# A change to a kernel

A Trainium2 kernel in raw Bass. Each change is traced through the code before it is run; then its result is given, and at the end why.

## The inputs

From the reference program:

~~~python
kernel_name = 'mk_adj_ffn_d2_adj_r2_2b304d'
~~~

The reference program's inputs, by name, type and shape:

~~~text
x: float32 [8192, 128]
adj: int32 [8192, 8192]
L0_gnn_W: float32 [128, 128]
L0_gnn_a: float32 [256, 1]
L0_ffn_W_gat: float32 [128, 16]
L0_ffn_att_src: float32 [4, 4]
L0_ffn_att_dst: float32 [4, 4]
L0_ffn_b_gat: float32 [16]
L0_ffn_ln_gamma: float32 [16]
L0_ffn_ln_beta: float32 [16]
L0_ffn_W1: float32 [4, 128, 256]
L0_ffn_b1: float32 [4, 256]
L0_ffn_W2: float32 [4, 256, 128]
L0_ffn_b2: float32 [4, 128]
L0_ffn_edge_index: int32 [2, 524288]
L1_gnn_W1: float32 [128, 128]
L1_gnn_b1: float32 [128]
L1_gnn_W2: float32 [128, 128]
L1_gnn_Ww: float32 [1, 128]
L1_gnn_bw: float32 [1]
L1_ffn_router_w: float32 [8, 128]
L1_ffn_w1: float32 [8, 341, 128]
L1_ffn_w2: float32 [8, 128, 341]
L1_ffn_w3: float32 [8, 341, 128]
~~~

## The kernel

This version passes the check below. Parts that the changes do not touch are left out, as marked.

~~~python
import math
from contextlib import ExitStack
import concourse.bass as bass
from concourse import mybir
ALU = mybir.AluOpType
ACT = mybir.ActivationFunctionType
AX = mybir.AxisListType
F32 = mybir.dt.float32
BF16 = mybir.dt.bfloat16
I32 = mybir.dt.int32
U16 = mybir.dt.uint16
U8 = mybir.dt.uint8
FP8 = mybir.dt.float8e4
P = 128
BANK = 512
# ... lines 16 to 19 left out
STEEP = 50.0
# ... lines 21 to 30 left out
class Phase:
# ... lines 32 to 41 left out
    def sbuf(self, name, shape, dtype=F32):
        return self.stack.enter_context(self.nc.sbuf_tensor(f"{self.tag}_{name}", shape, dtype))
    def psum(self, name, shape, dtype=F32):
        return self.stack.enter_context(self.nc.psum_tensor(f"{self.tag}_{name}", shape, dtype))
    def sem(self, name):
        sem = self.nc.alloc_semaphore(f"{self.tag}_{name}")
        self.taken.append(sem.num)
        return sem
    def sems(self, *names):
        return [self.sem(n) for n in names]
def norm_rows(nc, dve, step, X, Y, work, small, rsqrt_ready, sqrt_done, width):
    T = X.shape[1]
# ... lines 54 to 64 left out
def make_identity(nc, ident):
    with Phase(nc, "id") as ph:
        zeroed, made = ph.sems("zeroed", "made")
        with nc.Block() as block:
            @block.gpsimd
            def _(pool):
                nc.gpsimd.memset(ident[:], 0.0).then_inc(zeroed, 1)
                pool.wait_ge(zeroed, 1)
                nc.gpsimd.affine_select(out=ident[:], in_=ident[:], compare_op=ALU.not_equal, fill=1.0, base=0,
                                        pattern=[[-1, P]], channel_multiplier=1).then_inc(made, 1)
                pool.wait_ge(made, 1)
def project_l0(nc, ident, x, W, a, H, WD, work, srow, scol, dcol, low, levels):
    N, D = x.shape
    T = N // P
    G = T // 4
    with Phase(nc, "pj0") as ph:
        X = ph.sbuf("X", [P, T, D])
        XT = ph.sbuf("XT", [P, T, D])
        Wt = ph.sbuf("W", [P, D])
# ... lines 84 to 90 stand in the diff
        diag = ph.sbuf("diag", [2, 2])
        ones = ph.sbuf("ones", [2, P])
        lev = ph.sbuf("lev", [1, 1])
        ext_ok, ext_turned, diag_ok, all_ok = ph.sems("ext_ok", "ext_turned", "diag_ok", "all_ok")
# ... lines 95 to 101 stand in the diff
            def _(sp):
                sp.dma_start(Wt[:], W).then_inc(w_in, 16)
                sp.dma_start(Wlast[:], W[D - 1:D, :].to_broadcast([P, D])).then_inc(last_in, 16)
# ... lines 105 to 110 left out
            def _(dve):
                step = Chain(dve, dve_step)
                dve.wait_ge(last_in, 16)
# ... lines 114 to 116 left out
                dve.wait_ge(x_in, 64)
                norm_rows(nc, dve, step, X, H, work, small, var_ok, sqrt_ok, D)
                nc.vector.tensor_copy(small[:, 2, 0:1], small[:, 1, 0:1]).then_inc(xn_ok, 1)
# ... lines 120 to 127 stand in the diff
                step(nc.vector.memset(H[:, :, D - 1], 1.0))
# ... lines 129 to 134 stand in the diff
                step(nc.vector.tensor_scalar(ext[:, 1:2], ext[:, 1:2], -1.0, None, ALU.mult))
                step(nc.vector.memset(ones[:], 1.0))
                dve.sem_inc(ext_ok, 1)
# ... lines 138 to 142 left out
                step(nc.vector.tensor_scalar(low[:], ext[:, 0:1], -REACH, None, ALU.add))
                step(nc.vector.tensor_tensor(lev[:], ext[0:1, 0:1], ext[0:1, 1:2], ALU.add))
                step(nc.vector.tensor_scalar(lev[:], lev[:], 1.0, 1.0 / REACH, ALU.add, ALU.mult))
                step(nc.vector.tensor_scalar(lev[:], lev[:], 1.0, float(MOST_LEVELS), ALU.add, ALU.min))
                step(nc.vector.tensor_copy(levels[:], lev[:]))
            @block.scalar
# ... lines 149 to 157 stand in the diff
                nc.tensor.transpose(PS[:, 7, 0:D], Wt[:], ident[:]).then_inc(wt_ok, 1)
                pe.wait_ge(wt_out, 1)
                nc.tensor.matmul(PS[:, 7, 128:130], WT[:], a2[:], start=True, stop=True).then_inc(wa_ok, 1)
                pe.wait_ge(xn_ok, 1)
                pe.wait_ge(wa_out, 1)
                for g in range(G):
                    if g >= 2:
                        pe.wait_ge(xt_out, g - 1)
# ... lines 166 to 178 stand in the diff
                nc.tensor.matmul(PS[:, 7, P:P + 2], ones[:], diag[:], start=True, stop=True).then_inc(all_ok, 1)
def project_edges(nc, ident, x, X, W_gat, att_src, att_dst, XT, tab):
    N, D = x.shape
    T = N // P
    G = T // 4
    HE = W_gat.shape[1]
    NH, NE = att_src.shape
    with Phase(nc, "pj1") as ph:
# ... lines 187 to 193 left out
        PS = ph.psum("ps", [P, 4, BANK])
        x_in, w_in, neg_ok, exp_ok, var_ok, sqrt_ok, dve_step, y_ok = ph.sems(
            "x_in", "w_in", "neg_ok", "exp_ok", "var_ok", "sqrt_ok", "dve_step", "y_ok")
        xt_ok, xt_out, h_ok, tab_ok, tab_out = ph.sems("xt_ok", "xt_out", "h_ok", "tab_ok", "tab_out")
        with nc.Block() as block:
            @block.sync
            def _(sp):
                sp.dma_start(Y[:], x.rearrange("(t p) d -> p t d", p=P)).then_inc(x_in, 16)
                sp.dma_start(Wg[:], W_gat).then_inc(w_in, 16)
                for k, v in enumerate((att_src, att_dst)):
                    sp.dma_start(att[:, k, :], v.rearrange("(o h) e -> o (h e)", o=1).to_broadcast([P, HE])).then_inc(w_in, 16)
# ... lines 205 to 208 left out
            def _(dve):
# ... lines 210 to 217 left out
                for g in range(G):
                    if g % 2:
                        dve.wait_ge(xt_ok, g + 1)
                        nc.vector.tensor_copy(XT[:, 4 * g:4 * g + 4, :], PS[:, g % 2, :].rearrange("p (t d) -> p t d", t=4)).then_inc(xt_out, 1)
                dve.wait_ge(h_ok, 1)
# ... lines 223 to 232 left out
            def _(act):
# ... lines 234 to 237 left out
                for g in range(0, G, 2):
                    act.wait_ge(xt_ok, g + 1)
                    nc.scalar.copy(XT[:, 4 * g:4 * g + 4, :], PS[:, g % 2, :].rearrange("p (t d) -> p t d", t=4)).then_inc(exp_ok, 1)
            @block.tensor
            def _(pe):
                pe.wait_ge(y_ok, 1)
                pe.wait_ge(w_in, 48)
                def turned(g):
                    if g % 2:
                        pe.wait_ge(xt_out, g // 2 + 1)
# ... lines 248 to 254 left out
                for g in range(G):
# ... lines 256 to 259 left out
                    ins.then_inc(xt_ok, 1)
# ... lines 261 to 264 left out
                project(G - 1).then_inc(h_ok, 1)
def split_rows(nc, step, pos, rows_per, inv_rows, neg_rows, gap, q_int, rest, flip, q_out, idx_out):
    step(nc.vector.tensor_scalar(q_int, pos, inv_rows, None, ALU.mult))
    step(nc.vector.scalar_tensor_tensor(out=rest, in0=q_int, scalar=neg_rows, in1=pos, op0=ALU.mult, op1=ALU.add))
    step(nc.vector.scalar_tensor_tensor(out=flip, in0=rest, scalar=0.0, in1=q_int, op0=ALU.is_lt, op1=ALU.subtract))
    step(nc.vector.scalar_tensor_tensor(out=q_out, in0=rest, scalar=rows_per, in1=flip, op0=ALU.is_ge, op1=ALU.subtract))
    return nc.vector.scalar_tensor_tensor(out=idx_out, in0=q_out, scalar=gap, in1=pos, op0=ALU.mult, op1=ALU.add)
def sort_edges(nc, ident, edge_index, N, rec, plan, self_idx, self_rec, ctl, endi, endq, cont, repeat):
    E = edge_index.shape[1]
    CE = E // P
# ... lines 275 to 282 left out
    with Phase(nc, "sort") as ph:
# ... lines 284 to 289 left out
        before = ph.sbuf("before", [P, P])
# ... lines 291 to 296 left out
        with Phase(nc, "pack") as pk:
            src = pk.sbuf("src", [P, CE], I32)
            V = pk.sbuf("V", [P, CE])
            plain = pk.sbuf("plain", [P, CE])
            S = [pk.sbuf(f"S{k}", [P, CE], I32) for k in range(2)]
# ... lines 302 to 308 left out
            e_in, made, z_ok, step_p, dve_step, cnt_ok, tot_ok, fill_ok, fill_out = pk.sems(
# ... lines 310 to 522 left out
        with Phase(nc, "place") as pp:
# ... lines 524 to 542 left out
            passed, end_step, plan_ok, plan_out = pp.sems("passed", "end_step", "plan_ok", "plan_out")
# ... lines 544 to 636 left out
def scatter_records(nc, pool, ph, rec, plan, self_idx, self_rec, ctl):
# ... lines 638 to 643 left out
    ahead_in, copied, passed = ph.sem("ahead_in"), ph.sem("part_copied"), ph.sem("scat_passed")
# ... lines 645 to 648 left out
        pool.indirect_dma_start(rec, bass.IndirectOffsetOnAxis(ap=self_idx[:, f:f + 1], axis=0),
                                self_rec[:, f, :], None).then_inc(scat[f], 16)
# ... lines 651 to 678 left out
    T = score.shape[1]
# ... lines 680 to 691 left out
def gate_nodes(nc, ident, rec, tab, runs, carry, ctl, endi, endq, cont, repeat, b_gat, ln_gamma, ln_beta, gates):
    N, TW = tab.shape
# ... lines 694 to 697 left out
    S = NH + HE
# ... lines 699 to 703 left out
    with Phase(nc, "gat") as ph:
        state = ph.sbuf("state", [P, W])
        lastd = ph.sbuf("lastd", [P, 1])
        with Phase(nc, "runs") as pr:
# ... lines 708 to 723 left out
            passed, fill_ok, fill_out = pr.sems("passed", "fill_ok", "fill_out")
# ... lines 725 to 728 left out
            with nc.Block() as block:
# ... lines 730 to 765 left out
                def _(dve):
# ... lines 767 to 782 left out
                    with dve.Fori(0, pairs) as i:
                        step = LoopSteps(dve, dve_step, START + i * (2 * STEPS))
                        now = step.now
# ... lines 786 to 829 left out
                def _(act):
                    pairs = act.value_load(ctl[0:1, 1:2], min_val=1, max_val=LMAX // (2 * CK) - 1)
                    stored = act.snap(pairs * 16 + 1)
# ... lines 833 to 843 left out
        CE = ph.sbuf("CE", [P, NF, 2 * S])
        with Phase(nc, "carry") as pc:
            ends = pc.sbuf("ends", [P, 3, S])
            turned = pc.sbuf("turned", [S, 3, P])
            pen = pc.sbuf("pen", [S, P])
            MC = pc.sbuf("MC", [S, P + 1])
            VC = pc.sbuf("VC", [S, P + 1])
# ... lines 851 to 855 left out
            with nc.Block() as block:
                @block.vector
                def _(dve):
# ... lines 859 to 879 left out
                    nc.vector.tensor_tensor_scan(VC[:, 1:P + 1], ex[:, 1, :], ex[:, 0, :], 0.0, ALU.mult, ALU.add).then_inc(handed_ok, 1)
# ... lines 881 to 887 left out
                def _(pe):
# ... lines 889 to 894 left out
                    nc.tensor.transpose(PS[:, 1, S:2 * S], VC[:, 0:P], ident[0:S, 0:S]).then_inc(back_ok, 1)
# ... lines 896 to 901 left out
                def _(pool):
                    for f in range(NF):
                        pool.indirect_dma_start(RE[:, f, :], None, runs, bass.IndirectOffsetOnAxis(ap=endi[:, f:f + 1], axis=0)).then_inc(run_in, 16)
                    pool.wait_ge(carry_out, 16)
                    for f in range(NF):
                        pool.indirect_dma_start(CE[:, f, :], None, carry, bass.IndirectOffsetOnAxis(ap=endq[:, f:f + 1], axis=0)).then_inc(carry_in, 16)
                    pool.wait_ge(run_in, 16 * NF)
                    pool.wait_ge(carry_in, 16 * NF)
        with Phase(nc, "node") as pn:
# ... lines 911 to 928 left out
            par_in, dve_step, ex_ok, exp_ok, var_ok, sqrt_ok, top_ok, top_exp, gates_ok, gates_out = pn.sems(
                "par_in", "dve_step", "ex_ok", "exp_ok", "var_ok", "sqrt_ok", "top_ok", "top_exp", "gates_ok", "gates_out")
            with nc.Block() as block:
                @block.sync
                def _(sp):
                    for k, v in enumerate((b_gat, ln_gamma, ln_beta)):
                        sp.dma_start(par[:, k, :], v.rearrange("(o c) -> o c", o=1).to_broadcast([P, HE])).then_inc(par_in, 16)
                    sp.dma_start(lastrow[:], tab[N - 1:N, :].to_broadcast([P, TW])).then_inc(same_in, 16)
# ... lines 937 to 941 left out
                def _(dve):
# ... lines 943 to 947 left out
                    def row(k):
                        return par[:, k, :].unsqueeze(1).to_broadcast([P, NF, HE])
# ... lines 950 to 1001 left out
class LoopSteps:
# ... lines 1003 to 1008 left out
    def now(self, ins):
        self.eng.wait_ge(self.sem, self(ins))
def attend_leaky(nc, adj, adjT, H, WD, srow, scol, dcol, low, levels, prop, ident, beside):
    D = prop.shape[2]
    T = prop.shape[1] - 4
    N = T * P
    D1 = D + 1
    RT = 4
    R = RT * P
    NB = N // R
# ... lines 1019 to 1037 stand in the diff
        enough = ph.sbuf("enough", [P, T + RT])
        todo = ph.sbuf("todo", [P, T + RT])
        agg = ph.sbuf("agg", [P, R])
        res = ph.sbuf("res", [P, RT, D1])
        st = ph.sbuf("st", [P, 3, RT])
# ... lines 1043 to 1062 stand in the diff
            with eng.Fori(0, n) as l:
                if level_start is not None:
                    level_start(l)
                with eng.Fori(0, NB) as i:
                    body(l, i, l * NB + i, l * (NB + 1) + i)
                if level_end is not None:
                    level_end(l)
            return n
        with nc.Block() as block:
            @block.gpsimd
            def _(pool):
# ... lines 1074 to 1125 stand in the diff
                for b in range(NAT):
                    act.sem_inc(stored[b], 16)
                n = nested(act, level_start, body, lambda l: lift(l * NB + NB, l * (NB + 1) + NB))
                all_stored = act.snap(n * (16 * NB * C // NAT) + 16)
                for b in range(NAT):
                    act.wait_ge(stored[b], all_stored)
                    act.sem_inc(passed, 1)
            @block.vector
            def _(dve):
                def level_start(l):
                    step = LoopSteps(dve, dve_step, START + l * (AT_LEVEL + (NB + 1) * IN_BODY))
                    step.now(nc.vector.tensor_scalar(ev[:], dcol[:], low[:, 0:1], REACH, ALU.subtract, ALU.min))
                    step.now(nc.vector.tensor_scalar(fe[:, 0, :], ev[:], -FLAT, None, ALU.max))
                    step.now(nc.vector.tensor_tensor(flat[:], fe[:, 0, :], fe[:, 1, :], ALU.subtract))
                    step.now(nc.vector.tensor_copy(fe[:, 1, :], fe[:, 0, :]))
                    dve.sem_inc(ev_ok, 1)
                    step.now(nc.vector.tensor_scalar(enough[:, RT:], scol[:], low[:, 0:1], STEEP, ALU.add, ALU.is_ge))
                    step(nc.vector.tensor_scalar(enough[:, RT:], enough[:, RT:], 0.5 * math.exp(0.99 * STEEP), 5e-7, ALU.mult, ALU.max))
# ... lines 1144 to 1150 stand in the diff
                    dve.wait_ge(projected, e + 2)
                    step.now(nc.vector.tensor_copy(res[:].rearrange("p (b s) c -> p b s c", b=2), RES[:, :, :, 0:D1]))
                    dve.sem_inc(res_out, 1)
                    step(nc.vector.tensor_scalar(st[:, 1, :], res[:, :, D], 1e-30, None, ALU.max))
                    step.now(nc.vector.tensor_tensor(st[:, 0, :], res[:, :, D], enough[:, rows], ALU.is_gt))
                    step.now(nc.vector.tensor_tensor(st[:, 0, :], st[:, 0, :], todo[:, rows], ALU.mult))
                    step(nc.vector.tensor_tensor(todo[:, rows], todo[:, rows], st[:, 0, :], ALU.subtract))
                    step.now(nc.vector.reciprocal(st[:, 2, :], st[:, 1, :]))
# ... lines 1159 to 1187 stand in the diff
                    finish(step, l * (NB + 1) + NB, slice(T, T + RT))
                    nc.vector.tensor_scalar(low[:], low[:], -REACH, None, ALU.add).then_inc(low_ok, 1)
                    dve.wait_ge(low_ok, l + 1)
# ... lines 1191 to 1197 stand in the diff
                dve.sem_inc(res_out, 1)
                nc.vector.memset(fe[:], 0.0)
                step = LoopSteps(dve, dve_step)
                step(nc.vector.memset(todo[:], 1.0))
                step.now(nc.vector.memset(prop[:], 0.0))
                dve.wait_ge(sum_ok, 1)
                nc.vector.tensor_scalar(agg[:, 0:P], OUT[:, 0:P], 1.0 / N, None, ALU.mult).then_inc(sum_out, 1)
                dve.wait_ge(mean_ok, 1)
                nc.vector.tensor_copy(mean[:], RES[:, 0, 0, 0:D]).then_inc(mean_out, 1)
                n = nested(dve, level_start, body, level_end)
                with dve.Fori(0, T) as t:
                    row = prop[:, bass.ds(t + RT, 1), :].rearrange("p a d -> p (a d)")
# ... lines 1210 to 1231 stand in the diff
                    for t in range(RT):
# ... lines 1233 to 1248 stand in the diff
                    ins = nc.tensor.matmul(OUT[:, 0:P], H[:, k, :], one[:], start=(k == 0), stop=(k == T - 1))
                ins.then_inc(sum_ok, 1)
# ... lines 1251 to 1260 stand in the diff
    G = T // 4
    HID = W1.shape[0]
    with Phase(nc, "pj2") as ph:
# ... lines 1264 to 1267 left out
        bias = ph.sbuf("bias", [P, 3])
        c12 = ph.sbuf("c12", [D, 2])
        small = ph.sbuf("small", [P, 3, T])
        scol = ph.sbuf("scol", [P, T])
# ... lines 1272 to 1276 left out
        PS = ph.psum("ps", [P, 5, BANK])
        w_in, rep_ok, c_ok, c_out, var_ok, sqrt_ok, dve_step, h_ok, t_ok, t_out, d_ok = ph.sems(
            "w_in", "rep_ok", "c_ok", "c_out", "var_ok", "sqrt_ok", "dve_step", "h_ok", "t_ok", "t_out", "d_ok")
        ext_ok, turned_ok, diag_ok, all_ok, u_ok = ph.sems("ext_ok", "turned_ok", "diag_ok", "all_ok", "u_ok")
        with nc.Block() as block:
            @block.sync
            def _(sp):
# ... lines 1284 to 1286 left out
                sp.dma_start(bias[:, 0:1], b1.rearrange("(h o) -> h o", o=1)).then_inc(w_in, 16)
                sp.dma_start(bias[:, 1:2], bw.rearrange("(o c) -> o c", o=1).to_broadcast([P, 1])).then_inc(w_in, 16)
            @block.vector
            def _(dve):
                step = Chain(dve, dve_step)
                dve.wait_ge(w_in, 80)
                nc.vector.tensor_copy(wrep[:], wcol[:].to_broadcast([HID, P])).then_inc(rep_ok, 1)
# ... lines 1294 to 1297 left out
                dve.sem_inc(h_ok, 1)
                for g in range(G):
                    dve.wait_ge(t_ok, g + 1)
                    if g >= 2:
                        dve.wait_ge(d_ok, g - 1)
                    nc.vector.tensor_copy(FT[g % 2][:], PS[:, g % 2, :].rearrange("p (t d) -> p t d", d=D)).then_inc(t_out, 1)
                dve.wait_ge(d_ok, G)
# ... lines 1305 to 1332 left out
            def _(pe):
# ... lines 1334 to 1336 left out
                nc.tensor.matmul(PS[:, 3, 2:3], wrep[:], bias[:, 0:1], start=True, stop=True).then_inc(c_ok, 1)
                pe.wait_ge(c_out, 1)
                pe.wait_ge(h_ok, 1)
                for g in range(G + 1):
# ... lines 1341 to 1346 left out
                    if g:
# ... lines 1348 to 1351 left out
                        ins.then_inc(d_ok, 1)
# ... lines 1353 to 1356 left out
def attend_levels(nc, adjT, F, row_w, dcol, low, levels, prop, anyrow, ident):
    T, D = F.shape[1], F.shape[2]
    N = T * P
    D1 = D + 1
    QT = adjT.shape[3] // P
    JB = 8
    C = T // JB
    NQ = T // QT
    HQ = T // 4
    NBUF = 4
    GB = 2
    assert NQ % GB == 0 and C % NBUF == 0
    with Phase(nc, "at1") as ph:
# ... lines 1370 to 1376 left out
        OUT = ph.psum("out", [P, GB, QT, BANK])
        used, fin, dve_step, ev_ok, exp_ok, left_ok, part_ok, split_ok, passed = ph.sems(
            "used", "fin", "dve_step", "ev_ok", "exp_ok", "left_ok", "part_ok", "split_ok", "passed")
        in_b = [ph.sem(f"in{b}") for b in range(NBUF)]
# ... lines 1381 to 1383 left out
        def nested(eng, level_start, body):
            n = eng.value_load(levels[0:1, 0:1], min_val=1, max_val=MOST_LEVELS)
            with eng.Fori(0, n) as l:
                if level_start is not None:
                    level_start(l)
                with eng.Fori(0, NQ // GB) as i:
                    body(l, i, l * (NQ // GB) + i)
        with nc.Block() as block:
            @block.sync
            def _(sp):
                def body(l, i, q):
                    for g in range(GB):
                        for c in range(C):
                            k = g * C + c
                            sp.wait_ge(used, q * (GB * C) + k + 1)
                            sp.sem_inc(passed, 1)
                            sp.dma_start(MB[c % NBUF][:], adjT[i * GB + g, :, c * JB:(c + 1) * JB, :]).then_inc(in_b[c % NBUF], 16)
                nested(sp, None, body)
            @block.tensor
            def _(pe):
                def body(l, i, q):
                    for g in range(GB):
                        for c in range(C):
                            k = g * C + c
                            pe.wait_ge(in_b[c % NBUF], q * (16 * GB * C // NBUF) + 16 * (k // NBUF + 1))
                            pe.sem_inc(passed, 1)
                            if c == 0:
                                for x in range(QT):
                                    pe.wait_ge(fin, q * (GB * QT) + g * QT + x + 1)
                                pe.sem_inc(passed, 1)
# ... lines 1414 to 1419 left out
                        pe.sem_inc(passed, 1)
                pe.sem_inc(used, NBUF)
                nested(pe, lambda l: (pe.wait_ge(split_ok, l + 1), pe.sem_inc(passed, 1)), body)
            @block.scalar
            def _(act):
                def level_start(l):
                    act.wait_ge(ev_ok, l + 1)
                    nc.scalar.activation(ev[:], ev[:], ACT.Exp).then_inc(exp_ok, 1)
                    for h in range(4):
                        for k in range(2):
                            act.wait_ge(left_ok, l * 8 + 2 * h + k + 1)
                            nc.scalar.activation(parts[:, h * HQ:(h + 1) * HQ, k, :], left[h % 2][:], ACT.Copy).then_inc(part_ok, 1)
# ... lines 1432 to 1435 left out
            def _(dve):
                def level_start(l):
                    step = LoopSteps(dve, dve_step, START + l * (AT_LEVEL + NQ // GB * IN_BODY))
                    step.now(nc.vector.tensor_scalar(ev[:], dcol[:], low[:, 0:1], LEVEL, ALU.subtract, ALU.min))
                    step.now(nc.vector.tensor_scalar(low[:], low[:], -LEVEL, None, ALU.add))
                    dve.sem_inc(ev_ok, 1)
                    dve.wait_ge(exp_ok, l + 1)
                    step.now(nc.vector.tensor_scalar(ev[:], ev[:], 1.0 / BYTE_ONE, None, ALU.mult))
                    for h in range(4):
                        ts = slice(h * HQ, (h + 1) * HQ)
                        e = ev[:, ts]
                        step(nc.vector.tensor_copy(left[h % 2][:, :, D], e))
                        step.now(nc.vector.tensor_tensor(left[h % 2][:, :, 0:D], F[:, ts, :], e.unsqueeze(2).to_broadcast([P, HQ, D]), ALU.mult))
                        for k in range(2):
                            dve.sem_inc(left_ok, 1)
                            dve.wait_ge(part_ok, l * 8 + 2 * h + k + 1)
                            step.now(nc.vector.tensor_tensor(left[h % 2][:], left[h % 2][:], parts[:, ts, k, :], ALU.subtract))
                        ins = nc.vector.tensor_copy(parts[:, ts, 2, :], left[h % 2][:])
                    ins.then_inc(split_ok, 1)
                def finish(step, i, q, g, x):
# ... lines 1456 to 1467 left out
                    row = prop[:, t, :].rearrange("p a d -> p (a d)")
                    step.now(nc.vector.scalar_tensor_tensor(out=row, in0=res[:, 1, 0:D], scalar=st[:, 3:4], in1=row, op0=ALU.mult, op1=ALU.add))
                def body(l, i, q):
# ... lines 1471 to 1481 left out
def route_l1(nc, ident, X, F, anyrow, router_w, w1, w2, w3, XT, G, up, gate, down):
    T, D = X.shape[1], X.shape[2]
# ... lines 1484 to 1487 left out
    with Phase(nc, "rt") as ph:
# ... lines 1489 to 1499 left out
        PS = ph.psum("ps", [P, 7, BANK])
        w_in, var_ok, sqrt_ok, dve_step, y_ok, t_ok, t_out, l_ok, ex_ok, exp_ok = ph.sems(
            "w_in", "var_ok", "sqrt_ok", "dve_step", "y_ok", "t_ok", "t_out", "l_ok", "ex_ok", "exp_ok")
        r_ok, r_out, turned, up_out, gate_out, down_out = ph.sems("r_ok", "r_out", "turned", "up_out", "gate_out", "down_out")
# ... lines 1504 to 1589 left out
def experts(nc, tag, X, XT, G, hidden, up, down, gate=None, b1=None, b2=None, gates=None, out=None):
    T, D = X.shape[1], X.shape[2]
# ... lines 1592 to 1598 left out
    with Phase(nc, tag) as ph:
# ... lines 1600 to 1606 left out
        in_ok, one_ok, h_ok, silu_ok, hid_ok, y_ok, y_used, x_out = ph.sems(
# ... lines 1608 to 1610 left out
        with nc.Block() as block:
# ... lines 1612 to 1625 left out
            def _(pe):
                def hidden_part(g, e, k):
# ... lines 1628 to 1633 left out
                    ins.then_inc(h_ok, 1)
# ... lines 1635 to 1659 left out
            def _(act):
                if gate is None:
                    act.dma_start(G[:], gates.rearrange("(t p) e -> p t e", p=P)).then_inc(gates_in, 16)
                    act.wait_ge(in_ok, 16 * n_in)
                with act.Fori(0, NG) as g:
                    for e in range(NE):
                        for k, (o, n) in enumerate(parts):
                            u = e * K + k
                            act.wait_ge(h_ok, g * U + u + 1)
                            if gate is None:
                                nc.scalar.activation(HH[e % 2][k][0:n, :], HP[0:n, u % 2, 0, :], ACT.Gelu,
                                                     bias=b1col[0:n, e, k:k + 1]).then_inc(hid_ok, 1)
# ... lines 1672 to 1674 left out
            def _(dve):
# ... lines 1676 to 1680 left out
                def add(g, e, gx, ex):
# ... lines 1682 to 1684 left out
                    for q in range(GT):
                        t = bass.ds(gx * GT + q, 1)
                        xt = X[:, t, :].rearrange("p a d -> p (a d)")
                        ins = nc.vector.scalar_tensor_tensor(out=xt, in0=YP[:, ex % 2, q * D:(q + 1) * D],
# ... lines 1689 to 1715 left out
def graph_network(nc, x, adj, L0_gnn_W, L0_gnn_a, L0_ffn_W_gat, L0_ffn_att_src, L0_ffn_att_dst, L0_ffn_b_gat,
# ... lines 1717 to 1719 left out
    N, D = x.shape
    T = N // P
# ... lines 1722 to 1725 left out
    LMAX = (-(-(L0_ffn_edge_index.shape[1] + N) // (P * CHUNK)) + 1) * CHUNK
    def dram(name, shape, dtype=F32):
        return nc.dram_tensor(name, shape, dtype).ap()
    adjT = dram("adjT", (T // 4, P, T, 4 * P), U8)
    rec = dram("rec", (P * LMAX, 2), I32)
    plan = dram("plan", (P, L0_ffn_edge_index.shape[1] // P + 16, 3), I32)
    tab = dram("tab", (N, HE + 2 * NH))
# ... lines 1733 to 1738 stand in the diff
        repeat = top.sbuf("repeat", [P, T])
        endi = top.sbuf("endi", [P, T], I32)
        endq = top.sbuf("endq", [P, T], I32)
        cont = top.sbuf("cont", [P, T])
# ... lines 1743 to 1745 left out
        sort_edges(nc, ident, L0_ffn_edge_index, N, rec, plan, self_idx, self_rec, ctl, endi, endq, cont, repeat)
        wide = top.sbuf("X", [P, T + 4, D])
        X = wide[:, 4:, :]
# ... lines 1749 to 1755 stand in the diff
            levels = ph.sbuf("levels", [1, 1], I32)
            project_l0(nc, ident, x, L0_gnn_W, L0_gnn_a, H, WD, X, srow, scol, dcol, low, levels)
            attend_leaky(nc, adj, adjT, H, WD, srow, scol, dcol, low, levels, wide, ident,
                         beside=lambda pool, at: scatter_records(nc, pool, at, rec, plan, self_idx, self_rec, ctl))
        with Phase(nc, "f0") as ph:
            XT = ph.sbuf("XT", [P, T, D])
# ... lines 1762 to 1764 left out
            G = ph.sbuf("G", [P, T, NE0])
# ... lines 1766 to 1771 left out
        XT = top.sbuf("XT", [P, T, D])
        with Phase(nc, "g1") as ph:
            row_w = ph.sbuf("row_w", [P, T])
            dcol = ph.sbuf("dcol", [P, T])
            low = ph.sbuf("low", [P, 1])
# ... lines 1777 to 1779 left out
        G = top.sbuf("G", [P, T, NE1])
# ... lines 1781 to 1800 left out
~~~

## The check

Each version is built for the chip and then run in the instruction-level simulator with its race detector on. The run must end, and the outputs must be finite and agree with the reference within bounds. A version can fail by a data race, a semaphore race, a deadlock, NaN or inf, wrong values, a read of memory that it has not written, or a refusal by the build. The simulator fills memory that was never written with NaN and refuses most reads of bytes that still belong to an earlier tile. The race detector takes semaphore waits and drains, with what follows from them, as order. Queue order serves between TensorE's matmuls and transposes, except in the row-tile case below; on another engine it does not order a compute instruction's write after an earlier compute instruction's read, whatever the distance. It also counts as data races, when nothing orders them, two engines on one PSUM bank and 32-partition quadrant, reads included; two matmuls from different row tiles of one tiling mode into one bank and quadrant; and two Pool instructions in which different Q7 cores both read or both write the same 16 partitions, the cores being counted from each operand's start partition. A wait on an engine's compute instruction covers its earlier compute instructions. Most reads of SBUF or PSUM bytes last written under another tensor's name are refused, padding included.

## Change 1, to the kernel above

~~~diff
--- before.py
+++ after.py
@@ -84,7 +84,7 @@
         WT = ph.sbuf("WT", [P, D])
         a2 = ph.sbuf("a2", [P, 2])
         wa = ph.sbuf("wa", [P, 2])
-        wd = ph.sbuf("wd", [P, P])
+        srows = ph.sbuf("srows", [T, P])
         small = ph.sbuf("small", [P, 3, T])
         ext = ph.sbuf("ext", [P, 2])
         ext2 = ph.sbuf("ext2", [2, 1])
@@ -95,7 +95,8 @@
         PS = ph.psum("ps", [P, 8, BANK])
         x_in, w_in, var_ok, sqrt_ok, dve_step, xn_ok, wt_ok, wt_out, wa_ok, wa_out = ph.sems(
             "x_in", "w_in", "var_ok", "sqrt_ok", "dve_step", "xn_ok", "wt_ok", "wt_out", "wa_ok", "wa_out")
-        xt_ok, xt_out, d_ok, d_out, last_in = ph.sems("xt_ok", "xt_out", "d_ok", "d_out", "last_in")
+        xt_ok, xt_out, d_ok, last_in = ph.sems("xt_ok", "xt_out", "d_ok", "last_in")
+        scol_ok, s_turned, s_rows, s_out = ph.sems("scol_ok", "s_turned", "s_rows", "s_out")
         Wlast = ph.sbuf("Wlast", [P, D])
         with nc.Block() as block:
             @block.sync
@@ -120,8 +121,7 @@
                 dve.wait_ge(wt_ok, 1)
                 nc.vector.tensor_copy(WT[:], PS[:, 7, 0:D]).then_inc(wt_out, 1)
                 dve.wait_ge(wa_ok, 1)
-                step(nc.vector.tensor_copy(wa[:], PS[:, 7, 128:130]))
-                nc.vector.tensor_copy(wd[:], wa[:, 0:1].to_broadcast([P, P])).then_inc(wa_out, 1)
+                nc.vector.tensor_copy(wa[:], PS[:, 7, 128:130]).then_inc(wa_out, 1)
                 for g in range(G):
                     dve.wait_ge(xt_ok, g + 1)
                     nc.vector.tensor_copy(XT[:, 4 * g:4 * g + 4, :], PS[:, g % 2, :].rearrange("p (t d) -> p t d", t=4)).then_inc(xt_out, 1)
@@ -129,6 +129,7 @@
                 dve.wait_ge(d_ok, G)
                 both = PS[:, 6, 0:2 * T].rearrange("p (t k) -> p t k", k=2)
                 step(nc.vector.tensor_copy(scol[:], both[:, :, 0]))
+                dve.sem_inc(scol_ok, 1)
                 step(nc.vector.tensor_copy(dcol[:], both[:, :, 1]))
                 step(nc.vector.tensor_reduce(ext[:, 0:1], dcol[:], AX.X, ALU.max))
                 step(nc.vector.tensor_reduce(ext[:, 1:2], dcol[:], AX.X, ALU.min))
@@ -149,9 +150,12 @@
             def _(act):
                 act.wait_ge(var_ok, 1)
                 nc.scalar.activation(small[:, 1, :], small[:, 2, :], ACT.Sqrt).then_inc(sqrt_ok, 1)
-                for g in range(G):
-                    act.wait_ge(d_ok, g + 1)
-                    nc.scalar.copy(srow[:, BANK * g:BANK * g + BANK], PS[:, 4 + g % 2, :]).then_inc(d_out, 1)
+                act.wait_ge(s_turned, 1)
+                nc.scalar.copy(srows[:], PS[0:T, 5, 0:P]).then_inc(s_rows, 1)
+                act.wait_ge(s_rows, 1)
+                act.dma_start(srow[0:N, :].rearrange("(t p) o -> t (p o)", p=P), srows[:]).then_inc(s_out, 16)
+                act.dma_start(srow[N:, :].rearrange("(t p) o -> t (p o)", p=P), srows[0:4, :]).then_inc(s_out, 16)
+                act.wait_ge(s_out, 32)
             @block.tensor
             def _(pe):
                 pe.wait_ge(w_in, 48)
@@ -166,13 +170,12 @@
                     for k in range(4):
                         ins = nc.tensor.transpose(PS[:, g % 2, k * P:(k + 1) * P], H[:, 4 * g + k, :], ident[:])
                     ins.then_inc(xt_ok, 1)
-                    if g >= 2:
-                        pe.wait_ge(d_out, g - 1)
                     pe.wait_ge(xt_out, g + 1)
                     for k in range(4):
-                        nc.tensor.matmul(PS[:, 6, 2 * (4 * g + k):2 * (4 * g + k) + 2], XT[:, 4 * g + k, :], wa[:], start=True, stop=True)
-                    ins = nc.tensor.matmul(PS[:, 4 + g % 2, :], wd[:], XT[:, 4 * g:4 * g + 4, :], start=True, stop=True)
+                        ins = nc.tensor.matmul(PS[:, 6, 2 * (4 * g + k):2 * (4 * g + k) + 2], XT[:, 4 * g + k, :], wa[:], start=True, stop=True)
                     ins.then_inc(d_ok, 1)
+                pe.wait_ge(scol_ok, 1)
+                nc.tensor.transpose(PS[0:T, 5, 0:P], scol[:], ident[:]).then_inc(s_turned, 1)
                 pe.wait_ge(ext_ok, 1)
                 nc.tensor.transpose(PS[0:2, 7, 0:P], ext[:], ident[:]).then_inc(ext_turned, 1)
                 pe.wait_ge(diag_ok, 1)
@@ -1019,19 +1022,29 @@
     JB = CW // P
     C = T // JB
     LAG = 3
+    PROJECT = 4
     NBUF = 4
     NAT = 2
-    TURN_BACK = 6
-    assert C % NBUF == 0 and T % 2 == 0
+    V = T // 2
+    VC = JB // 2
+    ON_ACT = (1, 4, 6)
+    assert C % NBUF == 0 and V % 8 == 0
+    def copies(v):
+        act = (v + 1) // 8 * len(ON_ACT) + sum(k <= v % 8 for k in ON_ACT) if (v + 1) % 8 else (v + 1) // 8 * len(ON_ACT)
+        return act, v + 1 - act
+    def copier(v):
+        return 0 if v % 8 in ON_ACT else 1
+    PER_BLOCK = copies(V - 1)
     with Phase(nc, "at0") as ph:
         AD = [ph.sbuf(f"adj{b}", [P, RT, CW], I32) for b in range(NBUF)]
         AT = [ph.sbuf(f"turned{b}", [P, JB, R], U8) for b in range(NAT)]
-        RL = [ph.sbuf(f"rl{b}", [P, R]) for b in range(NBUF)]
-        PT = [ph.sbuf(f"pt{b}", [P, R]) for b in range(NBUF)]
+        RL = [ph.sbuf(f"rl{b}", [P, 2, R]) for b in range(NBUF)]
+        PT = [ph.sbuf(f"pt{b}", [P, 2, R]) for b in range(NBUF)]
         flat = ph.sbuf("flat", [P, T])
         fe = ph.sbuf("fe", [P, 2, T])
         steep = ph.sbuf("steep", [P, T])
         ev = ph.sbuf("ev", [P, T])
+        qs = ph.sbuf("qs", [P, R])
         qraw = ph.sbuf("qraw", [P, R])
         qrow = ph.sbuf("qrow", [P, R])
         less = ph.sbuf("less", [P, 1])
@@ -1043,20 +1056,19 @@
         mean = ph.sbuf("mean", [P, D])
         one = ph.sbuf("one", [P, P])
         identS = ph.sbuf("identS", [P, P], BF16)
-        TP = [ph.psum(f"tp{b}", [P, R]) for b in range(NBUF)]
+        TP = [ph.psum(f"tp{b}", [P, 2, R]) for b in range(2)]
         OUT = ph.psum("out", [P, R])
         RES = ph.psum("resp", [P, 2, 2, 256])
         start_ok, sum_ok, sum_out, mean_ok, mean_out, dve_step, passed = ph.sems(
             "start_ok", "sum_ok", "sum_out", "mean_ok", "mean_out", "dve_step", "passed")
         turned, relud, made, mult, agg_out, projected, res_out, ev_ok, exp_ok, q_ok, q_out = ph.sems(
             "turned", "relud", "made", "mult", "agg_out", "projected", "res_out", "ev_ok", "exp_ok", "q_ok", "q_out")
-        h_ok, low_ok = ph.sems("h_ok", "low_ok")
+        h_ok, low_ok, s_in = ph.sems("h_ok", "low_ok", "s_in")
         copied = [ph.sem("copied_act"), ph.sem("copied_dve")]
         in_b = [ph.sem(f"in{b}") for b in range(NBUF)]
         stored = [ph.sem(f"stored{b}") for b in range(NAT)]
         adj_t = adj.rearrange("(q t p) (c w) -> q c t p w", p=P, t=RT, w=CW)
         bits = [AD[b][:].rearrange("p t w -> p (t w)").bitcast(FP8).rearrange("p (t w k) -> p t w k", t=RT, k=4) for b in range(NBUF)]
-        RAHEAD = 2
         START, AT_LEVEL, IN_BODY = 2, 8, 9
         def nested(eng, level_start, body, level_end):
             n = eng.value_load(levels[0:1, 0:1], min_val=1, max_val=MOST_LEVELS)
@@ -1074,52 +1086,63 @@
                 beside(pool, ph)
             @block.sync
             def _(sp):
+                def row(i):
+                    return srow[bass.ds(i * R, R), :].rearrange("(o c) k -> o (c k)", o=1).to_broadcast([P, R])
+                def level_start(l):
+                    sp.wait_ge(q_ok, l * (NB + 1) + 1)
+                    sp.sem_inc(passed, 1)
+                    sp.dma_start(qs[:], row(0)).then_inc(s_in, 16)
                 def body(l, i, q, e):
                     for c in range(C):
-                        sp.wait_ge(turned, q * T + (c + 1) * JB)
+                        sp.wait_ge(turned, q * V + (c + 1) * VC)
                         sp.sem_inc(passed, 1)
                         for t in range(RT):
                             sp.dma_start(AD[c % NBUF][:, t, :], adj_t[i, c, t]).then_inc(in_b[c % NBUF], 16)
-                nested(sp, None, body, None)
+                        if c == 0:
+                            sp.wait_ge(q_ok, e + 2)
+                            sp.sem_inc(passed, 1)
+                            sp.dma_start(qs[:], row(i + 1)).then_inc(s_in, 16)
+                nested(sp, level_start, body, None)
             @block.scalar
             def _(act):
                 def level_start(l):
                     act.wait_ge(ev_ok, l + 1)
                     nc.scalar.activation(flat[:], flat[:], ACT.Exp, scale=0.01)
                     nc.scalar.activation(steep[:], ev[:], ACT.Exp, scale=0.99).then_inc(exp_ok, 1)
-                    act.wait_ge(q_ok, l * (NB + 1) + 1)
+                    act.wait_ge(q_ok, l * (NB + 1) + 2)
                     nc.scalar.activation(qrow[:], qraw[:], ACT.Exp, scale=0.99).then_inc(q_out, 1)
-                def relu(q, e, u):
-                    act.wait_ge(made, q * T + u + 1)
-                    if u == 0:
+                def relu(q, e, v):
+                    act.wait_ge(made, q * V + v + 1)
+                    if v == 0:
                         act.wait_ge(q_out, e + 1)
-                    nc.scalar.activation(RL[u % NBUF][:], qrow[:], ACT.Relu, bias=less[:], scale=steep[:, u:u + 1]).then_inc(relud, 1)
-                def copy(q, u):
-                    c = u // JB
-                    if u % JB == 0:
-                        act.wait_ge(stored[c % NAT], q * (16 * C // NAT) + 16 * (c // NAT) + 16)
-                    act.wait_ge(turned, q * T + u + 1 + NBUF * JB)
-                    nc.scalar.copy(AT[c % NAT][:, u % JB, :], TP[u % NBUF][:]).then_inc(copied[0], 1)
+                    for k in range(2):
+                        u = 2 * v + k
+                        ins = nc.scalar.activation(RL[v % NBUF][:, k, :], qrow[:], ACT.Relu, bias=less[:], scale=steep[:, u:u + 1])
+                    ins.then_inc(relud, 1)
+                def copy(q, v):
+                    c = v // VC
+                    act.wait_ge(stored[c % NAT], q * (16 * C // NAT) + 16 * (c // NAT) + 16)
+                    act.wait_ge(turned, q * V + v + 1 + NBUF * VC)
+                    nc.scalar.copy(AT[c % NAT][:, 2 * (v % VC):2 * (v % VC) + 2, :], TP[v % 2][:]).then_inc(copied[0], 1)
                 def store(i, q, c):
                     for x in range(2):
-                        act.wait_ge(copied[x], q * (T // 2) + (c + 1) * (JB // 2) + 2)
+                        act.wait_ge(copied[x], q * PER_BLOCK[x] + copies((c + 1) * VC - 1)[x] + 1)
                     act.dma_start(adjT[i, :, c * JB:(c + 1) * JB, :], AT[c % NAT][:]).then_inc(stored[c % NAT], 16)
                 def lift(q, e):
-                    act.wait_ge(mult, q * T + NBUF)
+                    act.wait_ge(mult, q * V + NBUF)
                     act.wait_ge(projected, e + 1)
                     nc.scalar.copy(agg[:], OUT[:]).then_inc(agg_out, 1)
                 def body(l, i, q, e):
-                    for u in range(T + RAHEAD):
-                        if u < T:
-                            relu(q, e, u)
-                        if u == RAHEAD:
+                    for v in range(V):
+                        relu(q, e, v)
+                        if v == 0:
                             lift(q, e)
-                        if u >= RAHEAD and (u - RAHEAD) % 2 == 0:
-                            copy(q, u - RAHEAD)
-                        if u % JB == RAHEAD + 3 and u > JB:
-                            store(i, q, u // JB - 1)
-                    act.wait_ge(q_ok, e + 2)
-                    act.wait_ge(relud, q * T + T)
+                        if v and copier(v - 1) == 0:
+                            copy(q, v - 1)
+                        if v % VC == 2 and v > VC:
+                            store(i, q, v // VC - 1)
+                    act.wait_ge(q_ok, e + 3)
+                    act.wait_ge(relud, q * V + V)
                     nc.scalar.activation(qrow[:], qraw[:], ACT.Exp, scale=0.99).then_inc(q_out, 1)
                     store(i, q, C - 1)
                 act.sem_inc(projected, 1)
@@ -1144,7 +1167,8 @@
                     dve.wait_ge(exp_ok, l + 1)
                     step.now(nc.vector.tensor_tensor(H[:], H[:], flat[:].unsqueeze(2).to_broadcast([P, T, D]), ALU.mult))
                     dve.sem_inc(h_ok, 1)
-                    step.now(nc.vector.tensor_scalar(qraw[:], srow[:, 0:R], low[:, 0:1], STEEP, ALU.add, ALU.min))
+                    dve.wait_ge(s_in, l * (16 * (NB + 1)) + 16)
+                    step.now(nc.vector.tensor_scalar(qraw[:], qs[:], low[:, 0:1], STEEP, ALU.add, ALU.min))
                     dve.sem_inc(q_ok, 1)
                     dve.sem_inc(passed, 1)
                 def finish(step, e, rows):
@@ -1159,29 +1183,32 @@
                     step.now(nc.vector.tensor_tensor(st[:, 2, :], st[:, 2, :], st[:, 0, :], ALU.mult))
                     step.now(nc.vector.tensor_tensor(res[:, :, 0:D], res[:, :, 0:D], st[:, 2, :].unsqueeze(2).to_broadcast([P, RT, D]), ALU.mult))
                     step.now(nc.vector.tensor_tensor(prop[:, rows, :], prop[:, rows, :], res[:, :, 0:D], ALU.add))
-                def copy(q, u):
-                    c = u // JB
-                    if u % JB == 1:
-                        dve.wait_ge(stored[c % NAT], q * (16 * C // NAT) + 16 * (c // NAT) + 16)
-                    dve.wait_ge(turned, q * T + u + 1 + NBUF * JB)
-                    nc.vector.tensor_copy(AT[c % NAT][:, u % JB, :], TP[u % NBUF][:]).then_inc(copied[1], 1)
-                def weigh(q, u):
-                    dve.wait_ge(copied[u % 2], q * (T // 2) + u // 2 + 3)
-                    dve.wait_ge(relud, q * T + u + 1)
-                    dve.wait_ge(mult, q * T + u + 1)
-                    nc.vector.scalar_tensor_tensor(out=PT[u % NBUF][:], in0=RL[u % NBUF][:], scalar=1.0, in1=AT[u // JB % NAT][:, u % JB, :],
+                def copy(q, v):
+                    c = v // VC
+                    dve.wait_ge(stored[c % NAT], q * (16 * C // NAT) + 16 * (c // NAT) + 16)
+                    dve.wait_ge(turned, q * V + v + 1 + NBUF * VC)
+                    nc.vector.tensor_copy(AT[c % NAT][:, 2 * (v % VC):2 * (v % VC) + 2, :], TP[v % 2][:]).then_inc(copied[1], 1)
+                def weigh(q, v):
+                    x = copier(v)
+                    dve.wait_ge(copied[x], q * PER_BLOCK[x] + copies(v)[x] + 1)
+                    dve.wait_ge(relud, q * V + v + 1)
+                    dve.wait_ge(mult, q * V + v + 1)
+                    nc.vector.scalar_tensor_tensor(out=PT[v % NBUF][:], in0=RL[v % NBUF][:], scalar=1.0,
+                                                   in1=AT[v // VC % NAT][:, 2 * (v % VC):2 * (v % VC) + 2, :],
                                                    op0=ALU.add, op1=ALU.mult).then_inc(made, 1)
                 def body(l, i, q, e):
                     step = LoopSteps(dve, dve_step, START + AT_LEVEL + l * (AT_LEVEL + (NB + 1) * IN_BODY) + i * IN_BODY)
-                    for u in range(T):
-                        if u % 2 == 0:
-                            copy(q, u + 1)
-                        weigh(q, u)
-                        if u == TURN_BACK + 4:
+                    copy(q, 0)
+                    for v in range(V):
+                        if v + 1 < V and copier(v + 1) == 1:
+                            copy(q, v + 1)
+                        weigh(q, v)
+                        if v == PROJECT + 3:
                             finish(step, e, bass.ds(i * RT, RT))
-                        if u == T // 2:
+                        if v == V // 2:
                             dve.wait_ge(q_out, e + 1)
-                            nc.vector.tensor_scalar(qraw[:], srow[:, bass.ds(i * R + R, R)], low[:, 0:1], STEEP, ALU.add, ALU.min).then_inc(q_ok, 1)
+                            dve.wait_ge(s_in, e * 16 + 32)
+                            nc.vector.tensor_scalar(qraw[:], qs[:], low[:, 0:1], STEEP, ALU.add, ALU.min).then_inc(q_ok, 1)
                     assert step.n == IN_BODY, step.n
                 def level_end(l):
                     step = LoopSteps(dve, dve_step, START + AT_LEVEL + l * (AT_LEVEL + (NB + 1) * IN_BODY) + NB * IN_BODY)
@@ -1191,7 +1218,7 @@
                 nc.vector.memset(one[:], 1.0)
                 nc.vector.memset(less[:], -1.0)
                 nc.vector.memset(OUT[:], 0.0)
-                nc.vector.memset(srow[:, N:N + R], 0.0)
+                dve.sem_inc(q_ok, 1)
                 nc.vector.memset(enough[:, 0:RT], 0.0)
                 nc.vector.tensor_scalar(identS[:], ident[:], 1.0 / BYTE_ONE, None, ALU.mult).then_inc(start_ok, 1)
                 dve.sem_inc(made, NBUF)
@@ -1210,22 +1237,27 @@
                     nc.vector.scalar_tensor_tensor(out=row, in0=mean[:], scalar=todo[:, bass.ds(t + RT, 1)], in1=row, op0=ALU.mult, op1=ALU.add)
             @block.tensor
             def _(pe):
-                def room(q, u):
-                    c = u // JB
-                    if u % JB == 0:
+                def room(q, v):
+                    c = v // VC
+                    if v % VC == 0:
                         pe.wait_ge(in_b[c % NBUF], q * (64 * C // NBUF) + 64 * (c // NBUF) + 64)
-                    pe.wait_ge(copied[u % 2], q * (T // 2) + u // 2 + 1)
-                def turn(u):
-                    c = u // JB
-                    for t in range(RT):
-                        o = (u % JB) * P
-                        ins = nc.tensor.matmul(TP[u % NBUF][:, t * P:(t + 1) * P], bits[c % NBUF][:, t, o:o + P, 0], identS[:], start=True, stop=True)
+                    x = copier((v - 2) % V)
+                    pe.wait_ge(copied[x], q * PER_BLOCK[x] + (copies(v - 2)[x] if v >= 2 else copies(V + v - 2)[x] - PER_BLOCK[x]) + 1)
+                def turn(v):
+                    c = v // VC
+                    for k in range(2):
+                        for t in range(RT):
+                            o = (2 * v + k) % JB * P
+                            ins = nc.tensor.matmul(TP[v % 2][:, k, t * P:(t + 1) * P], bits[c % NBUF][:, t, o:o + P, 0], identS[:], start=True, stop=True)
                     ins.then_inc(turned, 1)
-                def multiply(q, e, u):
-                    if u == 0:
+                def multiply(q, e, v):
+                    if v == 0:
                         pe.wait_ge(agg_out, e + 1)
-                    pe.wait_ge(made, q * T + u + 1 + NBUF)
-                    nc.tensor.matmul(OUT[:], H[:, u, :], PT[u % NBUF][:], start=(u == 0), stop=(u == T - 1)).then_inc(mult, 1)
+                    pe.wait_ge(made, q * V + v + 1 + NBUF)
+                    for k in range(2):
+                        u = 2 * v + k
+                        ins = nc.tensor.matmul(OUT[:], H[:, u, :], PT[v % NBUF][:, k, :], start=(u == 0), stop=(u == T - 1))
+                    ins.then_inc(mult, 1)
                 def project(e):
                     pe.wait_ge(agg_out, e + 1)
                     pe.wait_ge(res_out, e + 1)
@@ -1233,16 +1265,16 @@
                         ins = nc.tensor.matmul(RES[:, t // 2, t % 2, 0:D1], agg[:, t * P:(t + 1) * P], WD[:], start=True, stop=True)
                     ins.then_inc(projected, 1)
                 def body(l, i, q, e):
-                    for u in range(T + LAG):
-                        if u < T:
-                            room(q, u)
-                        if u >= LAG:
-                            multiply(q, e, u - LAG)
+                    for v in range(V + LAG):
+                        if v < V:
+                            room(q, v)
+                        if v >= LAG:
+                            multiply(q, e, v - LAG)
                         else:
                             pe.sem_inc(passed, 1)
-                        if u < T:
-                            turn(u)
-                        if u == TURN_BACK:
+                        if v < V:
+                            turn(v)
+                        if v == PROJECT:
                             project(e)
                 pe.wait_ge(start_ok, 1)
                 for k in range(T):
@@ -1251,10 +1283,10 @@
                 pe.wait_ge(sum_out, 1)
                 nc.tensor.matmul(RES[:, 0, 0, 0:D], agg[:, 0:P], WD[:, 0:D], start=True, stop=True).then_inc(mean_ok, 1)
                 pe.wait_ge(mean_out, 1)
-                pe.sem_inc(turned, NBUF * JB)
+                pe.sem_inc(turned, NBUF * VC)
                 pe.sem_inc(mult, NBUF)
                 for x in range(2):
-                    pe.sem_inc(copied[x], 2)
+                    pe.sem_inc(copied[x], 1)
                 nested(pe, lambda l: (pe.wait_ge(h_ok, l + 1), pe.sem_inc(passed, 1)), body, lambda l: project(l * (NB + 1) + NB))
 def project_l1(nc, X, H, work, row_w, dcol, low, levels, ident, W1, b1, W2, Ww, bw):
     T, D = X.shape[1], X.shape[2]
@@ -1733,6 +1765,7 @@
     runs = dram("runs", (P * LMAX, 2 * NH + HE))
     carry = dram("carry", (P, 2 * (NH + HE)))
     gates0 = dram("gates0", (N, NE0))
+    srow = dram("srow", (N + 4 * P, 1))
     with Phase(nc, "top") as top:
         ident = top.sbuf("ident", [P, P])
         ctl = top.sbuf("ctl", [1, 4], I32)
@@ -1749,7 +1782,6 @@
         with Phase(nc, "g0") as ph:
             H = ph.sbuf("H", [P, T, D])
             WD = ph.sbuf("WD", [P, D + 1])
-            srow = ph.sbuf("srow", [P, N + 4 * P])
             scol = ph.sbuf("scol", [P, T])
             dcol = ph.sbuf("dcol", [P, T])
             low = ph.sbuf("low", [P, 1])
~~~

### Trace

1. The hunks, in order.
 - project_l0 buffers: `wd` [P,P] goes; `srows` [T,P] comes.
 - Semaphores: `d_out` goes; `scol_ok, s_turned, s_rows, s_out` come.
 - DVE: `wa` now increments `wa_out` itself; `scol_ok` follows the `scol` copy.
 - ACT: four steps from PSUM bank 5 to DRAM `srow` replace the copies from banks 4 and 5.
 - PE: the `wd` matmul goes; a transpose into bank 5 comes.
 - attend_leaky sizes: pairs V=T/2, VC=JB/2, `copies`, `copier`, wider RL/PT, new `qs`, two TP tiles of [P,2,R].
 - SP: loads of `qs`, semaphore `s_in`, `q_ok` shifted by one.
 - ACT, DVE and PE: loops over pairs, new thresholds and new initial increments.
 - graph_network: `srow` moves from SBUF to DRAM (N+4P,1).

2. Does `srows` hold the old row values? `nc.tensor.transpose(PS[0:T, 5, 0:P], scol[:], ident[:])` gives [t,p] = scol[p,t], node t*128+p. The DMA view `"(t p) o -> t (p o)"` puts it at that offset. The tail rows N..N+511 get `srows[0:4]`, so they are written and finite; they feed only the unused last prefetch.

3. Order in project_l0. Is `scol` complete when `dve.sem_inc(scol_ok, 1)` fires? A sequencer increment does not wait for the engine, so `step` must. Chain's body is left out, but the old `step(copy wa)` directly followed by a copy reading `wa` needed that wait. PE waits `scol_ok`, ACT waits `s_turned`, then `s_rows` before the DMAs read `srows`, then `s_out` 32 = 16+16 before the phase ends. Bank 5 has no other user now. PE goes `scol_ok`, then `ext_ok`; DVE increments them in that order, with no wait on ACT between in the printed lines.

4. Does dropping `d_out` expose anything? It guarded banks 4 and 5 only. Banks 0 and 1 keep the `xt_out` waits, and bank 6 is read after `d_ok` reaches G, now incremented by the last projecting matmul.

5. Space. TP: 2 tiles × 2 banks = 4, OUT 1, RES 2: seven of eight. The `CW` line is left out, but the old store at `u % JB == RAHEAD + 3` = 5 needs JB>5; JB=8 gives VC=4, and C a multiple of 4 gives T≥32. At T=64, `srow` frees 8704×4 = 34816 bytes; RL and PT add 16384 and `qs` 2048: 16384 bytes fewer are needed.

6. `copies`: the conditional covers the whole sum. copies(0)=(0,1), copies(1)=(1,1), copies(7)=(3,5), copies(8)=(3,6), copies(15)=(6,10). For V=32, PER_BLOCK=(12,20).
 - `room` at q=0, v=0: copier(30)=0, threshold 12-12+1=1, met by the initial 1. v=1: copier(31)=1, 20-20+1=1. v=2: copier(0)=1, 1+1=2, the first DVE copy. At q=1, v=0: 12+1=13, all twelve ACT copies. So TP[v%2] is rewritten only after copy v-2.
 - `store` c=0: copies(3)=(1,3), waits 2 and 4. c=3 waits 7 and 11. ACT's last copy is 30, issued at v=31; 31 belongs to DVE.

7. Reuse of AT. Copy v overwrites pair v-8. The DMA side: chunk 2 waits `stored` 32, that is store 0, issued at ACT v=6. The reader side, on ACT: before copy(v) comes relu(v+1), waiting `made` ≥ v+2; with the initial 4 that is weigh(v-3). On DVE, queue order would not protect the write, so a semaphore is needed: weigh(v-2) waited `mult` ≥ v-1, meaning multiply(v-6), which waited on weigh(v-6). Pair v-8 is covered, also across blocks, since counts are global.

8. Reuse of RL and PT. relu(v) waits for weigh(v-4) before RL[v%4]; weigh(v) waits for multiply(v-4) before PT[v%4]. The second activation or matmul of each pair carries the increment, and a wait on it covers the first.

9. Could the pair loops block one another? PE trip v: copied(v-2), weigh(v-3), turn(v). DVE: copy(v+1) precedes weigh(v) and needs turn(v+1), hence multiply(v-2), hence weigh(v-2), already issued. weigh(v) needs relu(v), which needs weigh(v-4), and, where ACT copies, ACT's trip v+1, whose relu needs weigh(v-3). Chunk 2: DVE copy(8) before weigh(7) needs store(0) at ACT v=6, needing weigh(2). Last trips: PE v=32..34 multiply 29..31; only then turn(0) of the next block. DVE's copy(q+1,4) needs store(7), issued at ACT's body end, which needs `q_ok` e+3 from DVE at v=16. No cycle.

10. The `qs` stream. DVE starts `q_ok` at 1.
 - Level 0: SP sees 1, loads row(0), `s_in`=16. DVE computes `qraw`; `q_ok`=2. ACT waits l*(NB+1)+2=2.
 - e=0: SP waits 2, loads row(1), `s_in`=32. DVE at v=16 waits `q_out` 1 and `s_in` 32; `q_ok`=3. ACT's end waits 3.
 - Last, i=NB-1: row(NB) ends at N+512, the size of `srow`. `s_in` reaches 16(NB+1); the next level's SP waits NB+2, the count after that read.
 Each DMA is issued after the previous one was waited for and consumed, so neither `qs` nor `s_in` is shared in flight. SP's stall at c==0 of block 1 needs only DVE's middle of block 0, whose chunks are all issued.

11. DVE waits `exp_ok` first, and ACT's exp there follows its last `qraw` read; a wait on an engine's compute instruction covers its earlier compute instructions.

12. `lift` moved to v=0. It waits `mult` q*V+4, every multiply of the block before, and `projected` e+1, so `agg` was read. multiply(0) waits `agg_out` before OUT restarts, so ACT's read and PE's write of that bank stay apart. project at PE v=4, finish at DVE v=7: `projected` e+2 is reachable without later DVE work.

13. Loads: SP's chunk c waits turned q*V+(c+1)*4, with 16 initial: chunk c-4 is turned. Index `(2 * v + k) % JB * P` runs over 0..7 columns of 128. Matmul outputs stay in one bank each; the two-bank reads are legal, the Trainium skill (Advanced Engine Details) saying one instruction may read several banks. The step totals 8 and 9 are unchanged; the removed memset was no step.

14. The riskiest new access is the AT overwrite by DVE, closed by `dve.wait_ge(mult, q * V + v + 1)`; next is the `qs` reload, closed by `sp.wait_ge(q_ok, e + 2)`. Nothing followed here reaches a failure, so the forecast is a pass, with residual doubt on left-out lines such as CW and Chain.

Verdict before the run: it passes the check (chance of passing: 83 in 100).

### Result

The version passed the check.

## Why change 1 passed

A near version deadlocked:

~~~text
DeadlockException: Deadlock detected!
simulate(): machine quiescent with 7 timeline(s) still parked — deadlock:
  Core 0: DVE waits for SP, SP waits for DVE.
  The program has branches, so an instruction said to be still to come may never run.
  Core 0: DVE is stuck at I-2456 (TensorScalarPtr, kernel.py:1171): at0_s_in (Sem120) is 0 and must be >= 16. SP I-1794 (DMACopy, kernel.py:1094) would add 16, but comes 1 instruction after I-1793, where SP is stuck; 1 more instruction would add to it.
[cut]
~~~

From that version to this one:

~~~diff
--- before.py
+++ after.py
@@ -1110,5 +1110,5 @@
                     nc.scalar.activation(flat[:], flat[:], ACT.Exp, scale=0.01)
                     nc.scalar.activation(steep[:], ev[:], ACT.Exp, scale=0.99).then_inc(exp_ok, 1)
-                    act.wait_ge(q_ok, l * (NB + 1) + 1)
+                    act.wait_ge(q_ok, l * (NB + 1) + 2)
                     nc.scalar.activation(qrow[:], qraw[:], ACT.Exp, scale=0.99).then_inc(q_out, 1)
                 def relu(q, e, v):
@@ -1219,4 +1219,5 @@
                 nc.vector.memset(less[:], -1.0)
                 nc.vector.memset(OUT[:], 0.0)
+                dve.sem_inc(q_ok, 1)
                 nc.vector.memset(enough[:, 0:RT], 0.0)
                 nc.vector.tensor_scalar(identS[:], ident[:], 1.0 / BYTE_ONE, None, ALU.mult).then_inc(start_ok, 1)
~~~

The new `qs` stream makes a cycle at the start of level 0. SP loads `row(0)` only after `sp.wait_ge(q_ok, l * (NB + 1) + 1)`, which asks for 1. DVE's first computed increment of `q_ok` comes only after `dve.wait_ge(s_in, l * (16 * (NB + 1)) + 16)`, which asks for that load. The line that opens the cycle is `dve.sem_inc(q_ok, 1)` in DVE's set-up, before `nested`.

The near version lacks that line. Its message shows DVE at I-2456 with `at0_s_in` at 0, needing 16. SP's DMACopy I-1794 would add 16, but SP is stuck one instruction earlier, at I-1793. The message says only that SP waits for DVE; that I-1793 holds the `q_ok` wait is likely, and the printed lines fit it.

The extra count shifts every later value by one. ACT's first wait is therefore `l * (NB + 1) + 2`, so that it asks for the computed `qraw`; at `+ 1` the set-up count alone would meet it (not run). The deciding rule comes from the code: a wait needs an increment that does not itself depend on that wait.

After that the counts run 1, 2, 3 on `q_ok` against 16, 32 on `s_in`, and each reload of `qs` follows DVE's read.

On a chip. No chip run of this version is shown, and a pass in the simulator leaves that open.

The trace in hindsight. One detail of step 9 is false: `copier(4)` is 0, so `copy(q+1,4)` is ACT's, issued after `store(7)` in ACT's own queue; DVE's first copy that needs `store(7)` is 5, and the finding of no cycle stands. Step 10 decided it: it counts `q_ok` from 1, then 2, then 3, against `s_in` 16 and 32, and so closes the cycle that stopped the near version. Step 14 ranked the AT overwrite as riskiest and the `qs` reload second; the near run shows the start of the `qs` stream was the tighter place.

Step 3 rested on the left-out body of `Chain`, and step 5 on the left-out `CW` line (JB=8 is inferred). The pass settles both doubts only as far as the check goes: the `scol` hand-over raised no race, and the build found room.

To carry over. When a buffer moves from being resident to being reloaded under a consumed-count semaphore, check that the first load's wait is met by a set-up increment that does not need that load, and that every other wait on the same semaphore is shifted by that increment.
